# A change to a kernel

A Trainium2 kernel in raw Bass. Each change is traced through the code before it is run; then its result is given, and at the end why.

## The inputs

From the reference program:

~~~python
kernel_name = 'mk_conv_seq_d1_conv_nhwc512_e2e14b'
_drawn_inputs = setup_inputs
def setup_inputs(seed: int = 0):
    np.random.seed(seed)
    _w = jnp.asarray
    def _rec_inputs():
        import jax
        import jax.numpy as jnp
        _gk = jax.random.key(seed)
        x = 7.22e-05 + 1 * jax.random.normal(jax.random.fold_in(_gk, 1), (16, 32, 32, 512), jnp.float32)
        return x
    x = _rec_inputs()
    def _L0_conv_setup():
        import jax, jax.numpy as jnp
        import numpy as np
        GROUPS = 32
        EPS = 0.001
        def group_norm(x, gamma, beta):
            B, H, W, C = x.shape
            g = GROUPS
            xg = x.reshape(B, H, W, g, C // g)
            mean = jnp.mean(xg, axis=(1, 2, 4), keepdims=True)
            var = jnp.var(xg, axis=(1, 2, 4), keepdims=True)
            xn = (xg - mean) * jax.lax.rsqrt(var + EPS)
            xn = xn.reshape(B, H, W, C)
            return xn * gamma + beta
        key = jax.random.key(seed)
        ks = jax.random.split(key, 8)
        B, H, W, C = (16, 32, 32, 512)
        s = C ** (-0.5)
        return {'x': jax.random.normal(ks[0], (B, H, W, C), jnp.float32), 'gamma': jnp.ones((C,), jnp.float32), 'beta': jnp.zeros((C,), jnp.float32), 'wq': jax.random.normal(ks[1], (C, C), jnp.float32) * s, 'bq': jnp.zeros((C,), jnp.float32), 'wk': jax.random.normal(ks[2], (C, C), jnp.float32) * s, 'bk': jnp.zeros((C,), jnp.float32), 'wv': jax.random.normal(ks[3], (C, C), jnp.float32) * s, 'bv': jnp.zeros((C,), jnp.float32), 'wp': jax.random.normal(ks[4], (C, C), jnp.float32) * s, 'bp': jnp.zeros((C,), jnp.float32), 'index': 0}
    _L0_conv_all = _L0_conv_setup()
    _L0_conv_in = {k: v for k, v in _L0_conv_all.items() if k in ('gamma', 'beta', 'wq', 'bq', 'wk', 'bk', 'wv', 'bv', 'wp', 'bp', )}
    del _L0_conv_all
    return {
        "x": x,
        "L0_conv_gamma": _L0_conv_in["gamma"],
        "L0_conv_beta": _L0_conv_in["beta"],
        "L0_conv_wq": _L0_conv_in["wq"],
        "L0_conv_bq": _L0_conv_in["bq"],
        "L0_conv_wk": _L0_conv_in["wk"],
        "L0_conv_bk": _L0_conv_in["bk"],
        "L0_conv_wv": _L0_conv_in["wv"],
        "L0_conv_bv": _L0_conv_in["bv"],
        "L0_conv_wp": _L0_conv_in["wp"],
        "L0_conv_bp": _L0_conv_in["bp"],
    }
def setup_inputs(seed=0):
    import zlib
    import numpy as np
    out = dict(_drawn_inputs(seed))
    spreads = {'L0_conv_gamma': (1.0, 0.2),
     'L0_conv_beta': (0.0, 0.1),
     'L0_conv_bq': (0.0, 0.8),
     'L0_conv_bk': (0.0, 0.8),
     'L0_conv_bv': (0.0, 0.1),
     'L0_conv_bp': (0.0, 0.1)}
    factors = {}
    for name, (base, spread) in spreads.items():
        noise = np.random.default_rng([zlib.crc32(name.encode()), seed]).standard_normal(out[name].shape)
        drawn = base * np.exp(spread * noise) if base else spread * noise
        out[name] = jnp.asarray(drawn.astype(out[name].dtype))
    for name, factor in factors.items():
        out[name] = (out[name] * factor).astype(out[name].dtype)
    return out
~~~

## The kernel

This version passes the check below. Parts that the changes do not touch are left out, as marked.

~~~python
import concourse.bass as bass
from concourse import mybir
from contextlib import ExitStack
FP32 = mybir.dt.float32
F32R = mybir.dt.float32r
ALU = mybir.AluOpType
ACT = mybir.ActivationFunctionType
MAX = bass.bass_isa.ReduceOp.max
ADD = bass.bass_isa.ReduceOp.add
P = 128
BANK = 512
GROUPS = 32
EPS = 0.001
def group_norm_attention(nc, x, gamma, beta, wq, bq, wk, bk, wv, bv, wp, bp, out):
    B, H, W, C = x.shape
    N = H * W
    KC = C // P
    NT = N // P
    NH = N // BANK
    TH = NT // NH
    PG = P // (C // GROUPS)
    CG = C // GROUPS
# ... lines 23 to 26 left out
    BLOCKS, PRODUCTS = 7, 14
    SQ = 32
    NI = P // SQ
    NQ = 4
    TQ = N // NQ
    assert NI == KC and SQ % CG == 0
    x_quarters = x.rearrange("b h w c -> b (h w) c").rearrange("b (q j t) (i r) -> b q i t j r", q=NQ, t=SQ, i=NI)
    out_rows = out.rearrange("b h w c -> b (h w) c").rearrange("b (t p) c -> b p t c", p=P)
    ctx = ExitStack()
    with ctx:
        def sb(name, shape, dt=FP32, where=ctx):
            return where.enter_context(nc.sbuf_tensor(name, shape, dt))
        def sem(name):
            return ctx.enter_context(nc.semaphore(name))
        with ExitStack() as whole_input:
            x_t = sb("x_t", [P, NH, KC, BANK], where=whole_input)
# ... lines 43 to 46 left out
        with ExitStack() as sums:
            ab_sum = sb("ab_sum", [P, BLOCKS, 2, C // 2], where=sums)
# ... lines 49 to 55 left out
        with ExitStack() as sums:
            xs_hi = sb("xs_hi", [P, NH, KC, BANK], F32R, where=sums)
# ... lines 58 to 63 left out
        with ExitStack() as next_image:
            x_blk = sb("x_blk", [P, NQ, TQ // SQ * P], where=next_image)
# ... lines 66 to 83 left out
        with ExitStack() as sums:
            sb("above_u1", [P, 2, C], where=sums)
            u1, u2 = (sb(n, [P, C], where=sums) for n in ("u1", "u2"))
            sb("above_u3", [P, NT - 2, C], where=sums)
            u3 = sb("u3", [P, C], where=sums)
            sb("above_t_sum_1", [P, C], where=sums)
            t_sum_1 = sb("t_sum_1", [P, KC, BANK], where=sums)
        t_sum = (t_sum_0, t_sum_1)
        v_hi = sb("v_hi", [P, NT, C], F32R)
        v_lo = sb("v_lo", [P, NT, C], F32R)
        t_hi, t_lo = (pt_hi_1[:, 0:KC, :], v_hi[:, KC:NT, :]), (pt_hi_1[:, KC:NT, :], v_lo[:, KC:NT, :])
        score, pt_hi, pt_lo = (score_0, score_1), (pt_hi_0, pt_hi_1), (pt_lo_0, pt_lo_1)
        assert NT == 2 * KC and KC == 4
        with ExitStack() as setup:
            bq_wide, bk_wide, bp_wide, products = (sb(n, [P, C], where=setup)
# ... lines 99 to 113 stand in the diff
        shift = sb("shift", [P, BANK])
        total_part = sb("total_part", [P, BANK])
        top_part = (total_part, top_1)
        with ExitStack() as setup:
# ... lines 118 to 127 stand in the diff
        total = sb("total", [P, NT])
        total_inv = sb("total_inv", [P, NT])
# ... lines 130 to 137 stand in the diff
        s_wide = sem("wide_vectors_loaded")
        s_vec = sem("vectors_transposed")
        s_const = sem("constants_made")
        s_set = sem("setup_product_done")
        s_seth = sem("setup_hi_ready")
        s_setr = sem("setup_lo_ready")
        s_wph = sem("wp_hi_ready")
        s_wpl = sem("wp_lo_ready")
        s_again = [sem(f"w_{n}_loaded_in_order") for n in "kq"]
        s_bias = sem("out_bias_step")
        s_setv = sem("setup_vector_step")
# ... lines 149 to 161 left out
        s_xsl = sem("block_sum_of_x_lo_ready")
        s_prod = sem("block_product_done")
        s_u1 = sem("first_product_in_sbuf")
        s_u2 = sem("sum_of_two_products_ready")
        s_u3 = sem("sum_of_three_products_ready")
        s_first = sem("first_query_chunk_done")
        s_tc = sem("t_chunk_summed")
        s_th = sem("t_hi_ready")
# ... lines 170 to 177 stand in the diff
        s_norm = sem("chunk_normed")
        s_xh = sem("xn_hi_ready")
        s_xl = sem("xn_lo_ready")
        s_norm0 = sem("first_half_normed")
        s_xh0 = sem("first_half_hi_ready")
        s_xl0 = sem("first_half_lo_ready")
        s_rv = sem("row_sum_step")
        s_r = sem("row_ready")
# ... lines 186 to 197 left out
        s_y = sem("out_tile_ready")
        s_st = [sem(f"out_tile_stored_from_{i}") for i in range(TH)]
        block = ctx.enter_context(nc.Block())
        USES = ([("v", 0, m) for m in range(2)] + [("s", h, m) for h in range(NH) for m in range(NT)]
# ... lines 202 to 204 left out
        PLACE = {u: sum((w[0] == "s") == (u[0] == "s") for w in USES[:n]) for n, u in enumerate(USES)}
        assert NU % 4 == 0 and NU == SPLIT + SCORES
        BANK_1, BANK_6, BANK_7, BANK_5 = work[2], work[3], work[0], work[1]
        def final_half(n, h):
            return h == NH - 1 and isinstance(n, int) and n == B - 1
        def starts(n, h=0):
            return h == 0 and isinstance(n, int) and n == 0
        def use(n, *what):
            return n * NU + USES.index(what) + 1
        def bank_of(*what):
            return work[USES.index(what) % 4]
        def quarter_of(n, q):
            if starts(n):
                return score_0[:, q * NT // NQ:(q + 1) * NT // NQ, :].rearrange("p m n -> p (m n)")
            return x_blk[:, q, :]
        SET_BANKS = 7
        SET_WQ, SET_WK, SET_A, SET_WV, SET_A_LAST, SET_M = 0, KC, 2 * KC, 3 * KC - 1, 4 * KC - 1, 4 * KC
# ... lines 222 to 228 stand in the diff
            return t[:, s, 2 * r:2 * r + 2, :]
        def by_half(t):
            return t.rearrange("p (h q) -> p h q", q=BANK)
        SUM_AT = ((1, 1), (0, 1), (0, 0), (1, 0))
        WHOLE = ((A11, 0, 0), (A12, 1, 0), (A21, 0, 1), (A22, 1, 1))
        SUMS = (S1, S2, S3, S4)
        def whole_block(c, r):
            return a_full[:, 2 * c:2 * c + 2, r * C // 2:(r + 1) * C // 2]
        def block_parts(at):
            return (a21_hi[:], a21_lo[:]) if at == A21 else (ab_hi[:, at], ab_lo[:, at])
        def first_bank(h, j):
            return work[(2 * h + j) % 4]
        def earlier(n):
            return n - 1
        EXPS = {0: (0, 2), 1: (2, 4), 2: (4, 6), 3: (6, NT)}
# ... lines 244 to 249 stand in the diff
            for i in range(NI):
                queue.dma_start(dst[i * SQ:(i + 1) * SQ, :, :],
                                w.rearrange("(i k a) n -> i a k n", i=NI, k=KC)[i]).then_inc(loaded, 16)
        @block.sync
        def _(sp):
            def load_quarter(n, q):
                for i in range(NI):
                    sp.dma_start(quarter_of(n, q)[i * SQ:(i + 1) * SQ, :].rearrange("t (j r) -> t j r", r=P),
# ... lines 258 to 262 left out
            def store_tile(n, i):
                sp.wait_ge(s_y, n * NT + i + 1)
# ... lines 265 to 270 left out
            for vec, dst in ((bq, bq_wide), (bk, bk_wide), (bp, bp_wide)):
                sp.dma_start(dst[:], vec.partition_broadcast(P)).then_inc(s_wide, 16)
            if B > 1:
                sp.wait_ge(s_again[1], 16 * NI)
                sp.wait_ge(s_set, SET_WV + KC)
                sp.wait_ge(s_as, len(SUMS))
                sp.wait_ge(s_abl, len(WHOLE))
                for q in range(NQ):
                    load_quarter(1, q)
            sp.wait_ge(s_setv, SETV_VECTORS)
# ... lines 281 to 295 left out
            if B > 3:
                with sp.Fori(1, B - 2) as b:
                    image(b, 2)
            for b in range(max(B - 2, 0), B):
                image(b, B - 1 - b)
            for i in range(TH):
                sp.wait_ge(s_st[i], 16 * NH * B)
# ... lines 303 to 323 stand in the diff
                last = nc.gpsimd.tensor_tensor(at, at, out_bias[:, first:end], ALU.add)
                if end == C:
                    last.then_inc(s_res, 1)
            def await_top_part(n, h):
                pool.wait_ge(s_mx, (n * NH + h + 1) * (NT - 1))
                if not starts(n, h):
                    pool.wait_ge(s_sub, (n * NH + h) * NT)
# ... lines 331 to 333 left out
            def totals(n, h):
                if not starts(n, h):
                    pool.wait_ge(s_ti, n * NH + h)
                for m in range(1, NT):
# ... lines 338 to 340 left out
                    nc.gpsimd.tensor_tensor(total_part[:], score[h][:, 0, :] if m == 1 else total_part[:],
                                            score[h][:, m, :], ALU.add).then_inc(s_sum, 1)
# ... lines 343 to 345 left out
            def total_sum():
                nc.gpsimd.partition_all_reduce(total_part[:], total_part[:], P, ADD).then_inc(s_tt, 1)
            def row_sum(n):
                pool.wait_ge(s_rv, (n + 1) * KC)
                pool.sem_inc(s_turn, 1)
                nc.gpsimd.partition_all_reduce(row[:], row[:], P, ADD).then_inc(s_r, 1)
            for k in range(KC):
                pool.wait_ge(s_wph, k + 1)
                nc.gpsimd.tensor_tensor(wp_lo[:, k, :], w_p[:, k, :], wp_hi[:, k, :].bitcast(FP32),
                                        ALU.subtract).then_inc(s_wpl, 1)
# ... lines 356 to 358 left out
            nc.gpsimd.tensor_tensor(w_p[:, 0, :], w_p[:, 0, :], w_p[:, 1, :], ALU.add).then_inc(s_bias, 1)
            nc.gpsimd.tensor_tensor(w_p[:, 2, :], w_p[:, 2, :], w_p[:, 3, :], ALU.add).then_inc(s_bias, 1)
            pool.wait_ge(s_bias, 2)
            nc.gpsimd.tensor_tensor(out_bias[:], w_p[:, 0, :], w_p[:, 2, :], ALU.add).then_inc(s_bias, 1)
            pool.wait_ge(s_bias, BIAS_PARTS)
            nc.gpsimd.tensor_tensor(out_bias[:], out_bias[:], bp_wide[:], ALU.add).then_inc(s_bias, 1)
            pool.wait_ge(s_bias, BIAS_CHAIN)
            nc.gpsimd.partition_all_reduce(out_bias[:], out_bias[:], P, ADD).then_inc(s_bias, 1)
            def image(b, more):
# ... lines 368 to 380 left out
                if more:
# ... lines 382 to 388 left out
                if more:
# ... lines 390 to 400 left out
        def _(act):
            for n, vec in enumerate((gamma, beta)):
                act.dma_start(vec_rows[n * KC:(n + 1) * KC, :].rearrange("k (i a) -> k i a", a=SQ),
                              vec.rearrange("(i k a) -> k i a", i=NI, k=KC)).then_inc(s_small, 16)
            act.dma_start(vec_rows[2 * KC:3 * KC, :], bv.rearrange("(k p) -> k p", p=P)).then_inc(s_small, 16)
            def xn_split(n, first, end):
                for k in range(first, end):
                    act.wait_ge(s_norm, n * KC + k + 1)
                    nc.scalar.activation(by_half(xn_hi[:, k, :]), x_t[:, :, k, :], ACT.Copy).then_inc(s_xh, 1)
# ... lines 410 to 412 left out
            def sum_hi_parts(n, first, end):
                for i in range(first, end):
                    act.wait_ge(s_xs, earlier(n) * 4 + max(i + 1, 3))
                    nc.scalar.activation(quarter_block(xs_hi, *SUM_AT[i]), quarter_block(x_t, *SUM_AT[i]),
# ... lines 417 to 434 left out
            def score_out(n, h, m):
                if starts(n) and h and m == 0:
                    act.wait_ge(s_setv, SETV_VECTORS)
# ... lines 438 to 444 left out
            def pt_hi_parts(n, h, first, end, more):
                if h == 0 and first == 0 and end and more:
# ... lines 447 to 450 left out
            def setup_hi_parts(u0, dst, first=0, end=KC):
                for k in range(first, end):
                    act.wait_ge(s_set, u0 + k + 1)
                    nc.scalar.activation(dst[:, k, :], psum[:, (u0 + k) % SET_BANKS, :], ACT.Copy).then_inc(s_seth, 1)
            def first_split(k):
                act.wait_ge(s_norm0, k + 1)
                nc.scalar.activation(xn_hi[:, k, 0:BANK], x_t[:, 0, k, :], ACT.Copy).then_inc(s_xh0, 1)
            def second_split():
                for k in range(KC):
                    act.wait_ge(s_norm, k + 1)
                    nc.scalar.activation(xn_hi[:, k, BANK:N], x_t[:, 1, k, :], ACT.Copy).then_inc(s_xh, 1)
# ... lines 462 to 473 left out
            for at, c, r in WHOLE:
                nc.scalar.activation(block_parts(at)[0], whole_block(c, r), ACT.Copy).then_inc(s_abh, 1)
# ... lines 476 to 478 left out
            setup_hi_parts(SET_M, m_hi, 0, 2)
            for k in range(KC):
                first_split(k)
            setup_hi_parts(SET_M, m_hi, 2, KC)
# ... lines 483 to 485 left out
            act.wait_ge(s_setv, 1)
            for k in range(KC):
                nc.scalar.activation(w_p[:, k, :], w_p[:, k, :], ACT.Copy, scale=bv_c[:, k:k + 1]).then_inc(s_bp, 1)
            def image(b, more):
                if starts(b):
                    act.wait_ge(s_setv, SETV_WK_BQ)
# ... lines 492 to 497 left out
                if starts(b):
                    for j in range(KC):
                        first_query_hi(1, j)
                        if j == 0:
                            act.wait_ge(s_as, len(SUMS))
                            for at in SUMS:
                                nc.scalar.activation(ab_hi[:, at], ab_sum[:, at], ACT.Copy).then_inc(s_abh, 1)
# ... lines 505 to 508 left out
                for m in range(NT):
                    score_out(b, 1, m)
                    exps(b, 0, *EXPS.get(m, (0, 0)))
                    pt_hi_parts(b, 0, *SPLIT_UP.get(m, (0, 0)), more)
# ... lines 513 to 515 left out
                if more:
                    act.wait_ge(s_work, use(b, "v", 0, NT - 1))
                for j in range(KC):
                    pt_hi_parts(b, 1, 2 * j, 2 * j + 2, more)
                    if more:
                        xn_split(b + 1, j, j + 1)
                if more:
# ... lines 523 to 531 left out
        def _(dve):
            def lo_part(dst, src, hi, signal):
                nc.vector.tensor_tensor(dst, src, hi.bitcast(FP32), ALU.subtract).then_inc(signal, 1)
            def quarter_transpose(n, q):
# ... lines 536 to 538 left out
                blocks = quarter_of(n, q).rearrange("p (j k a) -> p k j a", k=KC, a=SQ)
                for k in range(KC):
                    last = nc.vector.transpose(
                        x_t[:, q * TQ // BANK, k, q * TQ % BANK:q * TQ % BANK + TQ].rearrange("p (j t) -> p j t", t=SQ), blocks[:, k])
                last.then_inc(s_tr, 1)
            def token_stats(n, h, first, end):
                dve.wait_ge(s_tr, n * NQ + (h + 1) * NQ // NH)
                for k in range(first, end):
                    last = nc.vector.bn_stats(bn[:, k, h, :], x_t[:, h, k, :])
# ... lines 548 to 576 stand in the diff
                    nc.vector.tensor_scalar(x_t[:, :, k, :], x_t[:, :, k, :], scale_c[:, k:k + 1], shift_c[:, k:k + 1],
                                            ALU.mult, ALU.add).then_inc(s_norm, 1)
# ... lines 579 to 585 stand in the diff
                    nc.vector.scalar_tensor_tensor(out=by_half(row[:]), in0=x_t[:, :, k, :], scalar=wq_bk[:, k:k + 1],
                                                   in1=by_half(row[:]), op0=ALU.mult, op1=ALU.add).then_inc(s_rv, 1)
            def xn_lo_parts(n, first, end):
                for k in range(first, end):
                    dve.wait_ge(s_xh, n * KC + k + 1)
                    lo_part(by_half(xn_lo[:, k, :]), x_t[:, :, k, :], by_half(xn_hi[:, k, :]), s_xl)
            def v_lo_part(n, m):
                dve.wait_ge(s_hi, n * SPLIT + m + 1)
                lo_part(v_lo[:, m, :], bank_of("v", 0, m), v_hi[:, m, :], s_free)
            def block_sums(n):
                for i in range(4):
                    if i == 0:
                        one, two, at, op = quarter_block(x_t, 0, 1), quarter_block(x_t, 0, 0), (0, 0), ALU.subtract
                    elif i == 1:
                        one, two, at, op = quarter_block(x_t, 1, 1), quarter_block(x_t, 0, 1), (0, 1), ALU.subtract
                    elif i == 2:
                        dve.wait_ge(s_xs, earlier(n) * 4 + 1)
                        one, two, at, op = quarter_block(x_t, 1, 1), quarter_block(x_t, 0, 0), (1, 1), ALU.subtract
                    else:
                        dve.wait_ge(s_xs, earlier(n) * 4 + 3)
                        one, two, at, op = quarter_block(x_t, 1, 0), quarter_block(x_t, 1, 1), (1, 0), ALU.subtract
                    nc.vector.tensor_tensor(quarter_block(x_t, *at), one, two, op).then_inc(s_xs, 1)
            def sum_lo_part(n, i):
                dve.wait_ge(s_xsh, earlier(n) * 4 + i + 1)
                lo_part(quarter_block(xs_lo, *SUM_AT[i]), quarter_block(x_t, *SUM_AT[i]),
                        quarter_block(xs_hi, *SUM_AT[i]), s_xsl)
            def first_query_lo(h, j):
                dve.wait_ge(s_th, h * KC + j + 1)
                nc.vector.scalar_tensor_tensor(out=t_lo[h][:, j, :], in0=first_bank(h, j), scalar=wk_bq[:, j:j + 1],
                                               in1=t_hi[h][:, j, :].bitcast(FP32), op0=ALU.add,
                                               op1=ALU.subtract).then_inc(s_tl, 1)
            def block_lo(at, made, whole):
                dve.wait_ge(s_abh, made)
                hi, lo = block_parts(at)
                lo_part(lo, whole, hi, s_abl)
            def queries(n):
                for p in range(2):
# ... lines 623 to 626 left out
                    nc.vector.tensor_tensor(u2[:], BANK_6, u1[:], ALU.add).then_inc(s_u2, 1)
                    dve.wait_ge(s_th, n * 8 + 4 * p + 1)
                    nc.vector.scalar_tensor_tensor(out=t_lo[0][:, p, :], in0=BANK_1, scalar=bias_0,
                                                   in1=t_hi[0][:, p, :].bitcast(FP32), op0=ALU.add,
                                                   op1=ALU.subtract).then_inc(s_tl, 1)
                    dve.wait_ge(s_u2, earlier(n) * 2 + p + 1)
                    dve.wait_ge(s_prod, done + 4)
                    nc.vector.tensor_tensor(u3[:], BANK_7, u2[:], ALU.add).then_inc(s_u3, 1)
                    dve.wait_ge(s_u3, earlier(n) * 2 + p + 1)
                    dve.wait_ge(s_prod, done + 5)
                    nc.vector.scalar_tensor_tensor(out=t_sum[1][:, 2 + p, :], in0=BANK_5, scalar=bias_1, in1=u3[:],
                                                   op0=ALU.add, op1=ALU.add).then_inc(s_tc, 1)
                    dve.wait_ge(s_prod, done + 6)
                    nc.vector.scalar_tensor_tensor(out=t_sum[0][:, 2 + p, :], in0=BANK_7, scalar=bias_1, in1=u2[:],
                                                   op0=ALU.add, op1=ALU.add).then_inc(s_tc, 1)
# ... lines 642 to 647 left out
                    nc.vector.scalar_tensor_tensor(out=t_sum[1][:, p, :], in0=BANK_5, scalar=bias_0, in1=u2[:],
                                                   op0=ALU.add, op1=ALU.add).then_inc(s_tc, 1)
# ... lines 650 to 664 left out
            def tile_shift(n, h):
                dve.wait_ge(s_r, n + 1)
                dve.wait_ge(s_par, n * NH + h + 1)
                own = row[:, h * BANK:(h + 1) * BANK]
                nc.vector.tensor_tensor(shift[:], shift[:], own, ALU.add).then_inc(s_sh, 1)
                dve.wait_ge(s_sh, 2 * (n * NH + h) + 1)
                nc.vector.tensor_tensor(shift[:], own, shift[:], ALU.subtract).then_inc(s_sh, 1)
            def shifts(n, h, first, end):
                for m in range(first, end):
                    if m == first:
                        dve.wait_ge(s_sh, 2 * (n * NH + h) + 2)
                    nc.vector.tensor_tensor(score[h][:, m, :], score[h][:, m, :], shift[:],
                                            ALU.add).then_inc(s_sub, 1)
# ... lines 678 to 682 left out
            def totals(n, h):
                tiles = slice(h * TH, (h + 1) * TH)
                dve.wait_ge(s_tt, n * NH + h + 1)
                if final_half(n, h):
                    nc.vector.reciprocal(total_inv[:, tiles], last_total).then_inc(s_ti, 1)
                    return
                for i in range(TH):
                    sums = total_part[:, i * P:(i + 1) * P]
                    last = nc.vector.tensor_tensor_reduce(
                        out=sums, in0=sums, in1=ident[:], scale=1.0, scalar=0.0, op0=ALU.mult, op1=ALU.add,
                        accum_out=total[:, h * TH + i:h * TH + i + 1])
                last.then_inc(s_tot, 1)
                dve.wait_ge(s_tot, n * NH + h + 1)
                nc.vector.reciprocal(total_inv[:, tiles], total[:, tiles]).then_inc(s_ti, 1)
            def tile_out(n, i):
# ... lines 698 to 700 left out
                at = x_res[:, i % TH, :]
                nc.vector.scalar_tensor_tensor(out=at, in0=o_ps[i % TH], scalar=total_inv[:, i:i + 1],
                                               in1=at, op0=ALU.mult, op1=ALU.add).then_inc(s_y, 1)
            def first_residual(i):
                dve.wait_ge(s_bias, BIAS_STEPS)
                dve.wait_ge(s_xr[i], 16)
                at = x_res[:, i, :]
                nc.vector.tensor_tensor(at, at, out_bias[:], ALU.add).then_inc(s_res, 1)
            def setup_lo_parts(u0, hi, lo, first=0, end=KC):
                for k in range(first, end):
                    dve.wait_ge(s_seth, u0 + k + 1)
# ... lines 712 to 718 stand in the diff
                    dve.wait_ge(s_setv, n + 1)
                    nc.vector.tensor_tensor_reduce(out=products[:], in0=left, in1=right, scale=1.0, scalar=0.0,
                                                   op0=ALU.mult, op1=ALU.add, accum_out=dst).then_inc(s_setv, 1)
            def first_norm(k, h, signal):
                at = x_t[:, h, k, :]
                nc.vector.tensor_scalar(at, at, scale_c[:, k:k + 1], shift_c[:, k:k + 1],
                                        ALU.mult, ALU.add).then_inc(signal, 1)
            def first_lo_part(k):
                dve.wait_ge(s_xh0, k + 1)
                lo_part(xn_lo[:, k, 0:BANK], x_t[:, 0, k, :], xn_hi[:, k, 0:BANK], s_xl0)
            def second_lo_parts():
                for k in range(KC):
                    dve.wait_ge(s_xh, k + 1)
                    lo_part(xn_lo[:, k, BANK:N], x_t[:, 1, k, :], xn_hi[:, k, BANK:N], s_xl)
# ... lines 733 to 735 left out
            nc.vector.tensor_copy(vec_cols[:], vec_ps).then_inc(s_setv, 1)
# ... lines 737 to 743 left out
            dve.wait_ge(s_sv, 1)
            channel_stats(0)
            for n, (at, c, r) in enumerate(WHOLE[:2]):
                block_lo(at, n + 1, whole_block(c, r))
            group_variance(0)
            for n, (at, c, r) in enumerate(WHOLE[2:]):
                block_lo(at, n + 3, whole_block(c, r))
            variance(0)
# ... lines 752 to 758 left out
            setup_lo_parts(SET_M, m_hi, m_lo, 0, 2)
# ... lines 760 to 762 left out
            setup_lo_parts(SET_M, m_hi, m_lo, 2, KC)
            def block_sum(at, left, right, op):
                nc.vector.tensor_tensor(ab_sum[:, at], left, right, op).then_inc(s_as, 1)
            def block_sums_of_a():
                a11, a12, a21, a22 = (whole_block(c, r) for r in range(2) for c in range(2))
                dve.wait_ge(s_seth, SET_A_LAST + 1)
                block_sum(S1, a21, a22, ALU.add)
                block_sum(S3, a11, a21, ALU.subtract)
                dve.wait_ge(s_as, 1)
                block_sum(S2, ab_sum[:, S1], a11, ALU.subtract)
                dve.wait_ge(s_as, 3)
                block_sum(S4, a12, ab_sum[:, S2], ALU.subtract)
            def first_queries():
                first_query_lo(0, 0)
                for k in range(KC):
                    first_norm(k, 1, s_norm)
                first_query_lo(0, 1)
                second_lo_parts()
                first_query_lo(0, 2)
                first_query_lo(0, 3)
                block_sums_of_a()
                v_lo_part(0, 0)
                v_lo_part(0, 1)
# ... lines 786 to 792 stand in the diff
                    row_part(0, j)
            def image(b, more):
                if starts(b):
                    first_queries()
                else:
                    v_lo_part(b, 0)
                    v_lo_part(b, 1)
                    queries(b)
                for m in range(NT):
                    if more and m == NT - 1:
                        dve.wait_ge(s_sv, (b + 1) * STAT_STEPS + 1)
                    top_part_step(b, 0, m)
                    if more:
                        for q in TRANSPOSED.get(m, ()):
                            quarter_transpose(b + 1, q)
                        if m in MEASURED:
                            token_stats(b + 1, *MEASURED[m])
                    if starts(b) and m in (4, 5):
# ... lines 811 to 816 stand in the diff
                tile_shift(b, 0)
# ... lines 818 to 831 stand in the diff
                totals(b, 0)
                v_lo_part(b, NT - 1)
                tile_shift(b, 1)
                shifts(b, 1, 0, NT)
                tile_out(b, 0)
                for j in range(KC):
                    pt_lo_parts(b, 1, 2 * j, 2 * j + 2)
                    if j:
# ... lines 840 to 848 stand in the diff
                    block_sums(b + 1)
                totals(b, 1)
                for i in range(TH, NT):
                    tile_out(b, i)
                    if more:
                        sum_lo_part(b + 1, i - TH)
            if B > 1:
# ... lines 856 to 861 left out
        def _(pe):
            def product(dst, pairs, ready=()):
                for n, (s_hi_, s_lo_, m_hi_, m_lo_) in enumerate(pairs):
# ... lines 865 to 868 left out
                    last = nc.tensor.matmul(dst, s_lo_, m_hi_, start=False, stop=n == len(pairs) - 1)
                return last
            def chunk(c):
                return slice(c * P, (c + 1) * P)
            def setup_bank(u):
# ... lines 874 to 879 left out
                return psum[:, u % SET_BANKS, :]
            def weight_transpose(u0, w, loaded):
                pe.wait_ge(loaded, 16)
                for j in range(KC):
                    bank = setup_bank(u0 + j).rearrange("p (k i a) -> p i k a", k=KC, i=NI)
                    for i in range(NI):
                        last = nc.tensor.transpose(bank[:, i], w[:, i, chunk(j)], ident[:])
                    last.then_inc(s_set, 1)
            def weight_product(u0, left_hi, left_lo, right_hi, right_lo, ready, first=0, end=KC):
                for k in range(first, end):
                    product(setup_bank(u0 + k), [(left_hi[:, j, chunk(k)], left_lo[:, j, chunk(k)], right_hi[:, j, :],
                                                  right_lo[:, j, :]) for j in range(KC)],
                            ready if k == 0 else ()).then_inc(s_set, 1)
            def work_bank(n, *what):
                u = USES.index(what)
                last = USES[u - 4]
# ... lines 896 to 902 left out
                                         (s_tc, done * 6 + 6))[what[2]]
                        pe.wait_ge(signal, value)
                elif what in (("v", 0, 0), ("v", 0, 1)) and starts(n):
                    pe.wait_ge(s_tl, 1 + what[2])
                elif not (before and starts(n)):
                    if last[0] == "s":
                        pe.wait_ge(s_sr, n * SCORES + PLACE[last] + 1 - before * SCORES)
# ... lines 910 to 920 stand in the diff
                if m == 0:
                    ready = ((s_setr, lo_rank(SET_M)),) if starts(n) else ((s_xl, n * KC),)
                product(dst, [(xn_hi[:, k, chunk(m)], xn_lo[:, k, chunk(m)], m_hi[:, k, :], m_lo[:, k, :])
                              for k in range(KC)], ready).then_inc(s_work, 1)
            def block_product(dst, at, p, right_hi, right_lo, r, s, adds=False):
                if right_hi is xn_hi:
                    hi, lo = (t[:, 2 * r:2 * r + 2, s * BANK:(s + 1) * BANK] for t in (right_hi, right_lo))
                else:
                    hi, lo = quarter_block(right_hi, r, s), quarter_block(right_lo, r, s)
                for k in range(2):
                    left_hi, left_lo = ab_hi[:, at, k, chunk(p)], ab_lo[:, at, k, chunk(p)]
# ... lines 932 to 934 left out
                    last = nc.tensor.matmul(dst, left_lo, hi[:, k], start=False, stop=k == 1,
                                            skip_group_check=adds)
                last.then_inc(s_prod, 1)
            def queries(n):
                for p in range(2):
# ... lines 940 to 946 left out
                    else:
                        pe.wait_ge(s_abl, len(WHOLE) + len(SUMS))
# ... lines 949 to 970 left out
            def first_queries(h):
                tokens = slice(h * BANK, (h + 1) * BANK)
                for j in range(KC):
# ... lines 974 to 977 left out
                    elif j == 2:
                        pe.wait_ge(s_setr, lo_rank(SET_M) + 1)
                    elif j == 3:
                        pe.wait_ge(s_setr, lo_rank(SET_M) + 2)
                    elif j == 1:
                        pe.wait_ge(s_seth, SET_A_LAST + 1)
                    for k in range(KC):
                        at, c, r = WHOLE[2 * (j // 2) + k // 2]
# ... lines 986 to 992 left out
                        hi, lo = (part[:, k % 2, chunk(j % 2)] for part in block_parts(at))
                        nc.tensor.matmul(first_bank(h, j), hi, xn_hi[:, k, tokens], start=k == 0, stop=False)
                        nc.tensor.matmul(first_bank(h, j), hi, xn_lo[:, k, tokens], start=False, stop=False)
                        last = nc.tensor.matmul(first_bank(h, j), lo, xn_hi[:, k, tokens], start=False, stop=k == KC - 1)
                    last.then_inc(s_first, 1)
            def score_tile(n, h, m):
# ... lines 999 to 1002 left out
                dst = work_bank(n, "s", h, m)
                for i, k in enumerate((0, 2, 1, 3)):
                    if h == m == 0 and starts(n):
                        pe.wait_ge(s_tl, k + 1)
                    elif h == m == 0:
                        pe.wait_ge(s_tl, n * 8 + 2 * i + 1)
                    nc.tensor.matmul(dst, xn_hi[:, k, chunk(m)], t_hi[h][:, k, :], start=i == 0, stop=False)
# ... lines 1010 to 1021 stand in the diff
                    if i % TH == 0:
                        pe.wait_ge(s_ptl, (n * NH + h) * NT + m + 1)
                    if i == 0 and m > 1:
                        pe.wait_ge(s_free, n * SPLIT + PLACE[("v", 0, m)] + 1)
                    queries = chunk(i % TH)
                    nc.tensor.matmul(dst, hi[:, m, queries], v_hi[:, m, :], start=m == 0, stop=False)
                    nc.tensor.matmul(dst, hi[:, m, queries], v_lo[:, m, :], start=False, stop=False)
                    end = nc.tensor.matmul(dst, lo[:, m, queries], v_hi[:, m, :], start=False, stop=m == NT - 1)
                end.then_inc(s_o, 1)
# ... lines 1031 to 1040 stand in the diff
            nc.tensor.transpose(vec_ps, vec_rows[:], ident[0:3 * KC, 0:3 * KC]).then_inc(s_vec, 1)
            weight_product(SET_A, wq_t_hi, wq_t_lo, wk_t_hi, wk_t_lo, ((s_setr, SET_WK),), 0, KC - 1)
# ... lines 1043 to 1053 stand in the diff
                v_tile(b, 0)
                v_tile(b, 1)
                if starts(b):
                    first_queries(1)
                else:
                    queries(b)
                for m in range(NT):
# ... lines 1061 to 1074 stand in the diff
                with pe.Fori(1, B - 1) as b:
                    image(b, True)
            image(B - 1, False)
_INS = ["x"] + ["L0_conv_" + n for n in ("gamma", "beta", "wq", "bq", "wk", "bk", "wv", "bv", "wp", "bp")]
def kernel(**inputs):
    import numpy as _np
    import concourse.bacc as _bacc
# ... lines 1082 to 1084 left out
    for name in _INS:
        a = _np.ascontiguousarray(inputs[name])
        arrays[f"in_{name}_dram"] = a
        args.append(nc.dram_tensor(f"in_{name}_dram", a.shape, mybir.dt.from_np(a.dtype), kind="ExternalInput").ap())
    args.append(nc.dram_tensor("out_dram", inputs["x"].shape, FP32, kind="ExternalOutput").ap())
# ... lines 1090 to 1092 left out
~~~

## The check

Each version is built for the chip and then run in the instruction-level simulator with its race detector on. The run must end, and the outputs must be finite and agree with the reference within bounds. A version can fail by a data race, a semaphore race, a deadlock, NaN or inf, wrong values, a read of memory that it has not written, or a refusal by the build. The simulator fills memory that was never written with NaN and refuses most reads of bytes that still belong to an earlier tile.

## Change 1, to the kernel above

~~~diff
--- before.py
+++ after.py
@@ -99,15 +99,14 @@
                                                    for n in ("bq_wide", "bk_wide", "bp_wide", "products"))
         x_res = sb("x_res", [P, TH, C])
         ident = sb("ident", [P, P])
-        ones = sb("ones", [P, 1])
-        group_avg = sb("group_avg", [P, P])
+        constants = sb("constants", [P, 1 + KC])
+        ones, minus_half = constants[:, 0:1], constants[:, 1:1 + KC]
         vec_cols = sb("vec_cols", [P, 3 * KC])
         gamma_c, beta_c, bv_c = (vec_cols[:, n * KC:(n + 1) * KC] for n in range(3))
-        minus_half = sb("minus_half", [P, KC])
         wk_bq = sb("wk_bq", [P, KC])
         wq_bk = sb("wq_bk", [P, KC])
-        bqbk = sb("bqbk", [P, 1])
-        bqbk_part = sb("bqbk_part", [P, 1])
+        bias_product = sb("bias_product", [P, 2])
+        bqbk, bqbk_part = bias_product[:, 0:1], bias_product[:, 1:2]
         out_bias = sb("out_bias", [P, C])
         with ExitStack() as setup:
             a21_hi, a21_lo = (sb(n, [P, 2, C // 2], F32R, where=setup) for n in ("a21_hi", "a21_lo"))
@@ -118,10 +117,11 @@
             vec_rows = sb("vec_rows", [3 * KC, P], where=setup)
         row = sb("row", [P, N])
         bn = sb("bn", [P, KC, NH, 6])
-        mv = sb("mv", [P, KC, 2])
-        g_mean = sb("g_mean", [P, KC])
+        moments, moments_t, spread = (sb(n, [P, 2, SQ]) for n in ("moments", "moments_t", "spread"))
+        group_sums = sb("group_sums", [P, 2, SQ // CG])
+        group_stats = moments_t
+        g_mean, g_var = group_stats[:, 0, 0:KC], group_stats[:, 1, 0:KC]
         dev = sb("dev", [P, KC])
-        g_var = sb("g_var", [P, KC])
         rstd = sb("rstd", [P, KC])
         scale_c = sb("scale_c", [P, KC])
         shift_c = sb("shift_c", [P, KC])
@@ -130,8 +130,7 @@
         psum = ctx.enter_context(nc.psum_tensor("psum", [P, 8, BANK], FP32))
         work = [psum[:, n, :] for n in range(4)]
         o_ps = [psum[:, 4 + i, :] for i in range(TH)]
-        stat = psum[:, 7, :]
-        vec_ps = stat[:, KC:4 * KC]
+        vec_ps = psum[:, 7, 0:3 * KC]
         last_total = psum[:, 0, 0:TH]
         s_wload = [sem(f"w_loaded{i}") for i in range(4)]
         s_small = sem("small_loaded")
@@ -170,8 +169,6 @@
         s_tl = sem("t_lo_ready")
         s_bp = sem("bp_share_ready")
         s_sr = sem("scores_in_sbuf")
-        s_stin = sem("stat_input_ready")
-        s_stat = sem("stat_bank_full")
         s_sv = sem("stat_step")
         s_pw_in = sem("variance_ready")
         s_pw = sem("rstd_ready")
@@ -222,7 +219,7 @@
         SETV_WK_BQ = KC + 1
         SETV_VECTORS = 2 * KC + 3
         BIAS_PARTS, BIAS_CHAIN, BIAS_STEPS = 3, 4, 5
-        STAT_STEPS = 6
+        MOMENTS, STAT_STEPS = 8, 11
         def lo_rank(u):
             return u if u < SET_A else u - (KC - 1) if u < SET_A_LAST else u - KC
         def quarter_block(t, r, s):
@@ -244,6 +241,7 @@
         SPLIT_UP = {2: (0, 2), 3: (2, 4), 4: (4, 6), 5: (6, NT)}
         TRANSPOSED = {0: (0, 1), 4: (2,), 5: (3,)}
         MEASURED = {2: (0, 0, 2), 3: (0, 2, KC), 6: (1, 0, KC)}
+        ABL_AT = {2: (0, 1), 3: (2,), 4: (3,)}
         def load_rows(queue, w, dst, loaded):
             queue.dma_start(dst[:], w.rearrange("(k p) n -> p k n", p=P)).then_inc(loaded, 16)
         def load_ordered(queue, w, dst, loaded):
@@ -303,21 +301,15 @@
         @block.gpsimd
         def _(pool):
             nc.gpsimd.memset(ident[:], 1.0).then_inc(s_const, 1)
-            nc.gpsimd.memset(ones[:], 1.0).then_inc(s_const, 1)
-            nc.gpsimd.memset(group_avg[:], 1.0 / CG).then_inc(s_const, 1)
-            nc.gpsimd.memset(minus_half[:], -0.5).then_inc(s_const, 1)
+            nc.gpsimd.memset(ones, 1.0).then_inc(s_const, 1)
+            nc.gpsimd.memset(minus_half, -0.5).then_inc(s_const, 1)
+            nc.gpsimd.memset(moments[:], 0.0).then_inc(s_const, 1)
             pool.wait_ge(s_const, 4)
             nc.gpsimd.affine_select(out=ident[:], in_=ident[:], compare_op=ALU.is_equal, fill=0.0, base=0,
                                     pattern=[[-1, P]], channel_multiplier=1).then_inc(s_const, 1)
-            g = group_avg[:].rearrange("p (g c) -> p g c", c=CG)
-            nc.gpsimd.affine_select(out=g, in_=g, compare_op=ALU.is_ge, fill=0.0, base=0,
-                                    pattern=[[-CG, PG], [0, CG]], channel_multiplier=1).then_inc(s_const, 1)
-            pool.wait_ge(s_const, 6)
-            nc.gpsimd.affine_select(out=g, in_=g, compare_op=ALU.is_ge, fill=0.0, base=CG - 1,
-                                    pattern=[[CG, PG], [0, CG]], channel_multiplier=-1).then_inc(s_const, 1)
             def root(n):
                 pool.wait_ge(s_pw_in, n + 1)
-                nc.gpsimd.tensor_tensor(rstd[:], g_var[:], minus_half[:], ALU.pow).then_inc(s_pw, 1)
+                nc.gpsimd.tensor_tensor(rstd[:], g_var, minus_half, ALU.pow).then_inc(s_pw, 1)
             def residual(n, i, first=0, end=C):
                 pool.wait_ge(s_xr[i % TH], 16 * (NH * n + i // TH + 1))
                 at = x_res[:, i % TH, first:end]
@@ -548,29 +540,43 @@
                 if h == NH - 1 and end == KC:
                     last.then_inc(s_sv, 1)
             def channel_stats(n):
+                if starts(n):
+                    dve.wait_ge(s_const, 4)
                 for k in range(KC):
-                    last = nc.vector.bn_aggr(mv[:, k, :], bn[:, k, :, :].rearrange("p h s -> p (h s)"))
-                last.then_inc(s_stin, 1)
+                    last = nc.vector.bn_aggr(moments[:, :, k], bn[:, k, :, :].rearrange("p h s -> p (h s)"))
+                last.then_inc(s_sv, 1)
             def group_variance(n):
-                dve.wait_ge(s_stin, n * 2 + 1)
-                dve.wait_ge(s_stat, n * 2 + 1)
-                nc.vector.tensor_copy(g_mean[:], stat[:, 0:KC])
-                nc.vector.tensor_tensor(dev[:], mv[:, :, 0], stat[:, 0:KC], ALU.subtract).then_inc(s_sv, 1)
-                dve.wait_ge(s_sv, n * STAT_STEPS + 2)
-                nc.vector.tensor_tensor(dev[:], dev[:], dev[:], ALU.mult).then_inc(s_sv, 1)
-                dve.wait_ge(s_sv, n * STAT_STEPS + 3)
-                nc.vector.tensor_tensor(dev[:], dev[:], mv[:, :, 1], ALU.add).then_inc(s_stin, 1)
+                step = n * STAT_STEPS + 1
+                by_group = moments_t[:].rearrange("p s (g c) -> p s g c", c=CG)
+                means, per_channel = by_group[:, 0], [P, SQ // CG, CG]
+                sums = [group_sums[:, n, :].unsqueeze(2).to_broadcast(per_channel) for n in range(2)]
+                of_groups = spread[:].rearrange("p s (g c) -> p s g c", c=CG)
+                dve.wait_ge(s_sv, step + 1)
+                nc.vector.transpose(moments_t[:], moments[:]).then_inc(s_sv, 1)
+                dve.wait_ge(s_sv, step + 2)
+                nc.vector.tensor_reduce(group_sums[:, 0, :], means, mybir.AxisListType.X, ALU.add).then_inc(s_sv, 1)
+                dve.wait_ge(s_sv, step + 3)
+                nc.vector.scalar_tensor_tensor(out=means, in0=sums[0], scalar=-1.0 / CG, in1=means,
+                                               op0=ALU.mult, op1=ALU.add).then_inc(s_sv, 1)
+                nc.vector.tensor_scalar(of_groups[:, 0], sums[0], 1.0 / CG, None, ALU.mult)
+                dve.wait_ge(s_sv, step + 4)
+                nc.vector.tensor_tensor(means, means, means, ALU.mult).then_inc(s_sv, 1)
+                dve.wait_ge(s_sv, step + 5)
+                nc.vector.tensor_reduce(group_sums[:, 1, :], by_group.rearrange("p s g c -> p g s c"),
+                                        mybir.AxisListType.XY, ALU.add).then_inc(s_sv, 1)
+                dve.wait_ge(s_sv, step + 6)
+                nc.vector.tensor_scalar(of_groups[:, 1], sums[1], 1.0 / CG, EPS, ALU.mult, ALU.add).then_inc(s_sv, 1)
             def variance(n):
-                dve.wait_ge(s_stat, n * 2 + 2)
-                nc.vector.tensor_scalar(g_var[:], stat[:, 0:KC], EPS, None, ALU.add).then_inc(s_pw_in, 1)
+                dve.wait_ge(s_sv, n * STAT_STEPS + MOMENTS)
+                nc.vector.transpose(group_stats[:], spread[:]).then_inc(s_pw_in, 1)
             def scale_and_shift(n):
                 dve.wait_ge(s_pw, n + 1)
                 nc.vector.tensor_tensor(scale_c[:], rstd[:], gamma_c, ALU.mult).then_inc(s_sv, 1)
-                dve.wait_ge(s_sv, n * STAT_STEPS + 4)
-                nc.vector.tensor_tensor(dev[:], g_mean[:], scale_c[:], ALU.mult).then_inc(s_sv, 1)
-                dve.wait_ge(s_sv, n * STAT_STEPS + 5)
+                dve.wait_ge(s_sv, n * STAT_STEPS + MOMENTS + 1)
+                nc.vector.tensor_tensor(dev[:], g_mean, scale_c[:], ALU.mult).then_inc(s_sv, 1)
+                dve.wait_ge(s_sv, n * STAT_STEPS + MOMENTS + 2)
                 nc.vector.tensor_tensor(shift_c[:], beta_c, dev[:], ALU.subtract).then_inc(s_sv, 1)
-                dve.wait_ge(s_sv, n * STAT_STEPS + 6)
+                dve.wait_ge(s_sv, (n + 1) * STAT_STEPS)
             def norm(n):
                 scale_and_shift(n)
                 for k in range(KC):
@@ -579,7 +585,7 @@
             def row_part(n, k):
                 dve.wait_ge(s_norm, n * KC + k + 1)
                 if k == 0:
-                    nc.vector.tensor_scalar(by_half(row[:]), x_t[:, :, 0, :], wq_bk[:, 0:1], bqbk_part[:],
+                    nc.vector.tensor_scalar(by_half(row[:]), x_t[:, :, 0, :], wq_bk[:, 0:1], bqbk_part,
                                             ALU.mult, ALU.add).then_inc(s_rv, 1)
                 else:
                     dve.wait_ge(s_rv, n * KC + k)
@@ -712,7 +718,7 @@
                     lo_part(lo[:, k, :], psum[:, (u0 + k) % SET_BANKS, :], hi[:, k, :], s_setr)
             vector_sums = [(w[:, k, :], vec[:], dst[:, k:k + 1]) for w, vec, dst in
                            ((w_k, bq_wide, wk_bq), (w_q, bk_wide, wq_bk)) for k in range(KC)]
-            vector_sums.append((bq_wide[:], bk_wide[:], bqbk[:]))
+            vector_sums.append((bq_wide[:], bk_wide[:], bqbk))
             def sum_products(first, end):
                 for n in range(first, end):
                     left, right, dst = vector_sums[n]
@@ -786,7 +792,7 @@
                 dve.wait_ge(s_again[1], 16 * NI)
                 sum_products(KC, 2 * KC + 1)
                 dve.wait_ge(s_setv, SETV_VECTORS - 1)
-                nc.vector.tensor_scalar(bqbk_part[:], bqbk[:], 1.0 / P, None, ALU.mult).then_inc(s_setv, 1)
+                nc.vector.tensor_scalar(bqbk_part, bqbk, 1.0 / P, None, ALU.mult).then_inc(s_setv, 1)
                 dve.wait_ge(s_setv, SETV_VECTORS)
                 for j in range(KC):
                     first_query_lo(1, j)
@@ -811,6 +817,8 @@
                         first_residual(m - 4)
                 if more:
                     channel_stats(b + 1)
+                    group_variance(b + 1)
+                    variance(b + 1)
                 if starts(b):
                     first_residual(2)
                     first_residual(3)
@@ -818,14 +826,13 @@
                 shifts(b, 0, 0, NT)
                 for m in range(NT):
                     top_part_step(b, 1, m)
-                    if more and m == 3:
-                        group_variance(b + 1)
                     if m > 1:
                         pt_lo_parts(b, 0, m - 2, m - 1)
-                if more:
-                    variance(b + 1)
                 pt_lo_parts(b, 0, NT - 2, NT)
                 for m in range(2, NT - 1):
+                    if starts(b):
+                        for n in ABL_AT.get(m, ()):
+                            block_lo(SUMS[n], len(WHOLE) + n + 1, ab_sum[:, SUMS[n]])
                     v_lo_part(b, m)
                     if more and m == 4:
                         norm(b + 1)
@@ -840,9 +847,6 @@
                         tile_out(b, j)
                 if more:
                     xn_lo_parts(b + 1, 0, KC)
-                if starts(b):
-                    for n, at in enumerate(SUMS):
-                        block_lo(at, len(WHOLE) + n + 1, ab_sum[:, at])
                 if more:
                     for k in range(KC):
                         row_part(b + 1, k)
@@ -910,11 +914,6 @@
                     else:
                         pe.wait_ge(s_free, n * SPLIT + PLACE[last] + 1 - before * SPLIT)
                 return bank_of(*what)
-            def group_sum(n, step, rhs):
-                pe.wait_ge(s_stin, n * 2 + step + 1)
-                if step == 0 and not (isinstance(n, int) and n < 2):
-                    pe.wait_ge(s_y, (n - 1) * NT)
-                nc.tensor.matmul(stat[:, 0:KC], group_avg[:], rhs, start=True, stop=True).then_inc(s_stat, 1)
             def v_tile(n, m):
                 dst = work_bank(n, "v", 0, m)
                 ready = ()
@@ -1010,12 +1009,10 @@
                     nc.tensor.matmul(dst, xn_hi[:, k, chunk(m)], t_lo[h][:, k, :], start=False, stop=False)
                     last = nc.tensor.matmul(dst, xn_lo[:, k, chunk(m)], t_hi[h][:, k, :], start=False, stop=i == KC - 1)
                 last.then_inc(s_work, 1)
-            def out_tile(n, i, more):
+            def out_tile(n, i):
                 h = i // TH
                 if i >= TH or not starts(n):
                     pe.wait_ge(s_y, n * NT + i - TH + 1)
-                if i == TH - 1 and more:
-                    pe.wait_ge(s_pw_in, n + 2)
                 dst = o_ps[i % TH]
                 hi, lo = pt_hi[h], pt_lo[h]
                 for m in range(NT):
@@ -1031,10 +1028,10 @@
                 if final_half(n, h) and i == TH + 1:
                     pe.wait_ge(s_sum, (n + 1) * NH * (NT - 1))
                     for c in range(TH):
-                        summed = nc.tensor.matmul(last_total[:, c:c + 1], total_part[:, chunk(c)], ones[:, 0:1],
+                        summed = nc.tensor.matmul(last_total[:, c:c + 1], total_part[:, chunk(c)], ones,
                                                   start=True, stop=True)
                     summed.then_inc(s_tt, 1)
-            pe.wait_ge(s_const, 6)
+            pe.wait_ge(s_const, 5)
             weight_transpose(SET_WQ, w_q, s_wload[0])
             weight_transpose(SET_WK, w_k, s_wload[1])
             pe.wait_ge(s_small, 16 * 3)
@@ -1043,11 +1040,7 @@
             weight_transpose(SET_WV, w_v, s_wload[2])
             weight_product(SET_A_LAST - (KC - 1), wq_t_hi, wq_t_lo, wk_t_hi, wk_t_lo, (), KC - 1, KC)
             parts = (wv_t_hi, wv_t_lo, wp_hi, wp_lo, ((s_setr, lo_rank(SET_WV)), (s_wpl, 0)))
-            weight_product(SET_M, *parts, 0, 1)
-            group_sum(0, 0, mv[:, :, 0])
-            weight_product(SET_M, *parts, 1, 2)
-            group_sum(0, 1, dev[:])
-            weight_product(SET_M, *parts, 2, KC)
+            weight_product(SET_M, *parts)
             def image(b, more):
                 if starts(b):
                     first_queries(0)
@@ -1061,14 +1054,10 @@
                     score_tile(b, 0, m)
                 for m in range(NT):
                     score_tile(b, 1, m)
-                    if more and m == 2:
-                        group_sum(b + 1, 0, mv[:, :, 0])
-                    if more and m == 6:
-                        group_sum(b + 1, 1, dev[:])
                 for m in range(2, NT):
                     v_tile(b, m)
                 for i in range(NT):
-                    out_tile(b, i, more)
+                    out_tile(b, i)
             if B > 1:
                 image(0, True)
             if B > 2:
~~~

### Trace

1. Hunks in order.
 - SBUF: `constants` holds `ones` and `minus_half`; `bias_product` holds `bqbk` and `bqbk_part`. `group_avg`, `mv` and the separate `g_mean`, `g_var` go. `moments`, `moments_t`, `spread` [128,2,32] and `group_sums` [128,2,2] come; `group_stats` aliases `moments_t`.
 - PSUM: `stat` goes; `vec_ps` becomes bank 7, columns 0..11.
 - Semaphores: `s_stin` and `s_stat` go; `MOMENTS, STAT_STEPS = 8, 11`.
 - GpSimd: the fourth memset is now `moments`; the `group_avg` selects go.
 - VectorE: group statistics by 32x32 transposes; `group_variance` and `variance` move up beside `channel_stats`; four `block_lo` calls move into the v loop by `ABL_AT`.
 - TensorE: `group_sum` and the `s_pw_in` wait of `out_tile` go; `s_const` wait 6 becomes 5.

2. Space. Removed: 512 (`group_avg`) + 32 + 16 + 16 = 576 bytes a partition. Added: 3*256 + 16 = 784. The merged pairs keep their bytes. Net growth is about 208 bytes before padding. The total cannot be formed because many allocations are left out. The merging of small tensors hints that room is scarce, so some doubt stays.

3. `s_const`. Memsets of `ident`, `ones`, `minus_half`, `moments` give 1 to 4. `pool.wait_ge(s_const, 4)` precedes the `affine_select`, which gives 5. Can VectorE's `dve.wait_ge(s_const, 4)` be met without `moments`? Only the four memsets can reach 4, so no. TensorE's 5 can be met only with the `ident` select done, and `ones` is older still. In the printed code only the wait before `group_avg`'s second select and TensorE's own wait, now 5, asked for values above 5.

4. Do the transposed statistics mean the right thing? Channels split as "(i k a)" with a of 32, so partition 32i+a and column k hold channel 128i+32k+a. A group of 16 channels is half a quadrant in one column. `bn_aggr(moments[:, :, k], ...)` writes mean to [:,0,k] and variance to [:,1,k]; columns 4..31 stay zero from the memset, so nothing unwritten is read. After `nc.vector.transpose(moments_t[:], moments[:])`, partition 32i+k, column a holds that channel. The Trainium skill, on VectorE, says its transpose works in independent 32x32 blocks; this code needs exactly that, once for each of the two rows s.

5. Arithmetic. `by_group` is [128,2,2,16]; `means` is [128,2,16]. The first reduce gives the sum of 16 means. `scalar_tensor_tensor` gives mean_c - sum/16 in place with identical patterns, and then it is squared. The second reduce over "p g s c" with XY sums squared deviations plus variances, 32 terms per group, into [128,2]. Times 1/16 plus EPS is the group variance with epsilon, as before. `of_groups[:, 0]` gets sum/16. Both rows of `spread` are wholly written: 2 groups by 16 columns. The transpose back puts group values at partition 32i+a, column k; `g_mean` and `g_var` take columns 0:4, as wanted. Rows for k above 3 give 0 and EPS and fall in unused columns.

6. `s_sv` run for n = 0: `token_stats` 1, `channel_stats` 2, transpose 3, reduce 4, subtraction 5, square 6, reduce 7, scaling 8, `scale_c` 9, `dev` 10, `shift_c` 11. Waits: step+1=2, 3, 4, 5, 6, 7, then MOMENTS=8, 9, 10, 11. Each matches the producer just before. For n = 1 the base is 11: `dve.wait_ge(s_sv, (b + 1) * STAT_STEPS + 1)` asks 12, met by `token_stats(1, 1, 0, 4)` at m=6. For n = 15: token statistics 166, final wait 176 = 16*11.

7. The unsignalled `tensor_scalar(of_groups[:, 0], ...)`: is it complete before `variance` transposes `spread`? The next reader waits for 8, carried by the third VectorE instruction after it. The Trainium skill gives VectorE a strict FIFO queue and warns that a read straight after a write needs a semaphore or an intervening operation; both a later signal and intervening operations are there. It reads `group_sums[:, 0]`, already awaited at step+3.

8. Does overwriting `moments_t` harm GpSimd's `root`? `root(n)` reads `g_var` after `s_pw_in` n+1, given by the transpose itself. The next write to `moments_t` is in `group_variance(n+1)`; before that VectorE passed `dve.wait_ge(s_pw, n + 1)` in `scale_and_shift(n)`, so that read has ended. `g_mean` is read on VectorE, before `shift_c`, with 11 awaited. Inside one image, the second reduce's read of `moments_t` ends before value 7, ahead of the final transpose.

9. Bank 7 without the removed waits. `vec_ps` is copied out early with a signal on `s_setv`. First write of `o_ps[3]`, image 0, i=3: the `tensor_copy` preceded the VectorE work whose `s_ptl` TensorE awaits at i=0. Image n, i=3: `pe.wait_ge(s_y, n * NT + i - TH + 1)` is n*8, all earlier tiles. The `s_pw_in` wait protected only the vanished statistics. Setup products use banks 0 to 6.

10. Lost waits on `s_stat`: VectorE no longer waits through `s_stat` behind score tiles 2 and 6. What follows on VectorE before the next TensorE-derived wait? `pt_lo_parts` has its own waits inside lines left out. `v_lo_part` waits `s_hi`, which comes after the v tiles and hence after the scores in TensorE order. `norm` touches `x_t`, already overwritten for the same image by `quarter_transpose`. `xn_lo_parts` waits `s_xh`, behind ACT's `s_work` wait on the last v tile. TensorE lost its `s_stin` waits, and no printed matmul leaned on them; `product` keeps its `ready` pairs, with `parts` whole at k=0.

11. Moved `block_lo`: m=2 takes n=0,1 (waits `s_abh` 5, 6), m=3 takes 7, m=4 takes 8. ACT makes those after `act.wait_ge(s_as, len(SUMS))` within its first queries, with no need of later VectorE work, so no cycle forms. `ab_sum` is read earlier than formerly, which shortens its life. `ab_lo` at S1..S4 is written earlier; what its bytes may overlap is in left-out allocations. TensorE's `s_abl` 8 in `queries(1)` is met, and the sync queue's 4 is still the WHOLE blocks, by counts in order.

12. Deadlock over the earlier `variance(b+1)`: it only brings `s_pw_in` forward. GpSimd's `root` place is left out, but `norm(b + 1)` still waits for it at the same m=4.

13. Operand rules: all new operands are fp32 SBUF, starting at partition 0, at 4-byte offsets; GpSimd touches no PSUM. Broadcast inputs have step 0 only on the free axis.

14. Weighing: no printed line fails. The riskiest new access is the overwrite of `moments_t` by the next image while `root` may read it, closed by `dve.wait_ge(s_pw, n + 1)`. Remaining doubt is the unseen space total and what `ab_lo` shares. The forecast is a pass.

Verdict before the run: it passes the check (chance of passing: 83 in 100).

### Result

The version passed the check. It also gave the right result on a Trainium2 chip.

## Why change 1 passed

A near version failed with a data race:

~~~text
RaceCondition: Single-core race (core 0)
READ(shift_c) without proper synchronization with prior op WRITE(shift_c) which is DVE instruction #56, but this READ is only synchronized with DVE instructions through #55.
Prior Instruction I-1498 : DVE TensorTensor wait:S[stat_step]>=10 out=[dt.float32@shift_c_set:[[4, 128], [1, 4]]] in=[dt.float32@vec_cols_set+4:[[12, 128], [1, 4]], dt.float32@dev_set:[[4, 128], [1, 4]]] op=AluOpType.subtract  update:S[stat_step]++1
[cut]
~~~

From that version to this one:

~~~diff
--- before.py
+++ after.py
@@ -220,5 +220,5 @@
         SETV_VECTORS = 2 * KC + 3
         BIAS_PARTS, BIAS_CHAIN, BIAS_STEPS = 3, 4, 5
-        MOMENTS, STAT_STEPS = 7, 10
+        MOMENTS, STAT_STEPS = 8, 11
         def lo_rank(u):
             return u if u < SET_A else u - (KC - 1) if u < SET_A_LAST else u - KC
@@ -568,12 +568,12 @@
                 nc.vector.tensor_scalar(of_groups[:, 1], sums[1], 1.0 / CG, EPS, ALU.mult, ALU.add).then_inc(s_sv, 1)
             def variance(n):
-                dve.wait_ge(s_sv, n * STAT_STEPS + 1 + MOMENTS)
+                dve.wait_ge(s_sv, n * STAT_STEPS + MOMENTS)
                 nc.vector.transpose(group_stats[:], spread[:]).then_inc(s_pw_in, 1)
             def scale_and_shift(n):
                 dve.wait_ge(s_pw, n + 1)
                 nc.vector.tensor_tensor(scale_c[:], rstd[:], gamma_c, ALU.mult).then_inc(s_sv, 1)
+                dve.wait_ge(s_sv, n * STAT_STEPS + MOMENTS + 1)
+                nc.vector.tensor_tensor(dev[:], g_mean, scale_c[:], ALU.mult).then_inc(s_sv, 1)
                 dve.wait_ge(s_sv, n * STAT_STEPS + MOMENTS + 2)
-                nc.vector.tensor_tensor(dev[:], g_mean, scale_c[:], ALU.mult).then_inc(s_sv, 1)
-                dve.wait_ge(s_sv, n * STAT_STEPS + MOMENTS + 3)
                 nc.vector.tensor_tensor(shift_c[:], beta_c, dev[:], ALU.subtract).then_inc(s_sv, 1)
                 dve.wait_ge(s_sv, (n + 1) * STAT_STEPS)
~~~

The change could most easily have broken in the recount of `s_sv`. One image now adds eleven: token statistics 1, `bn_aggr` 2, transpose 3, reduce 4, subtraction 5, square 6, reduce 7, scaling 8, `scale_c` 9, `dev` 10, `shift_c` 11. The line that keeps it right is `MOMENTS, STAT_STEPS = 8, 11`, which makes the last wait, `dve.wait_ge(s_sv, (n + 1) * STAT_STEPS)`, ask 11 for n = 0.

The near version had `MOMENTS, STAT_STEPS = 7, 10` for the same eleven increments. Its `shift_c` subtraction waited 0 + 7 + 3 = 10, the `S[stat_step]>=10` of the message, and raised the count to 11. The final wait also asked 10, already met by `dev`. So the reader was synchronized only through #55, likely the `dev` multiply, and not with #56, the subtraction I-1498. The message does not name the reader; likely it is a normalization `tensor_scalar` taking `shift_c[:, k:k + 1]`.

The rule, from the message and the Trainium skill on VectorE: a read after a write on VectorE needs a wait or an explicit drain that covers the write. The near version on a chip: not run.

The trace in hindsight. Step 6 decided it: it counted all eleven increments and matched the waits for 2 to 11, as well as 12 for the second image's first wait and 176 = 16*11 for the last. That is exactly where the near version was short: its final wait asked 10 for 11 at n = 0, and would ask 160 for 176 at n = 15. Step 14 named another access, `moments_t` against `root`, as riskiest; its closure in step 8 holds for later images, while the first image's call of `scale_and_shift` lies in left-out lines.



The result settles the space doubt of step 2, and for the simulated schedule what `ab_lo` shares in step 11. Steps 10 and 12 rested partly on left-out lines, the waits in `pt_lo_parts` and the place of `root`.

To carry over. When a change adds steps to a chain counted by one semaphore, recount the increments of a whole round and check that the per-round constant equals that count, above all in the wait after the last write.
